# A change to a kernel

A Trainium2 kernel in raw Bass for eight cores. Each change is traced through the code before it is run; then its result is given, and at the end why.

## The inputs

From the reference program:

~~~python
kernel_name = 'mk_rec_standalone_d1_rec_r8_54cc5c'
~~~

The reference program's inputs, by name, type and shape, before any split over the cores:

~~~text
r_emb: float32 [2048, 320]
L0_rec_bn_weight: float32 [320]
L0_rec_bn_bias: float32 [320]
L0_rec_bn_mean: float32 [320]
L0_rec_bn_var: float32 [320]
L0_rec_se_w1: float32 [5, 40]
L0_rec_se_w2: float32 [40, 5]
L0_rec_w_bl: float32 [8, 8]
L0_rec_d_w1: float32 [1024, 12480]
L0_rec_d_b1: float32 [1024]
L0_rec_d_w2: float32 [512, 1024]
L0_rec_d_b2: float32 [512]
L0_rec_d_w3: float32 [1, 512]
L0_rec_d_b3: float32 [1]
~~~

## The kernel

This version passes the check below.

~~~python
import concourse.bass as bass
from concourse import mybir
CORES = 8
BATCH, FIELDS, EMB = 2048, 40, 8
ROWS = FIELDS * EMB
HID1, HID2, RED = 1024, 512, 5
BN_EPS = 1e-5
P = 128
HALF = P // 2
NB = BATCH // CORES
BTILES = NB // P
BANK = 512
HALVES = HID1 // BANK
GROUP = HALF // EMB
PHASES = 2
ROT = GROUP
KT2 = HID1 // P
PER_BANK = BANK // P
PARTS = 2
BLOCKS = [(0, 1), (2, 3), (4, 4), (1, 3), (3, 2)]
NATURAL = 3
LEFT = [(0, 1), (0, 2), (3, 2)]
LEFT_RUNS = [(1, 1, 0, 1), (0, 0, 0, 2), (1, 2, 1, 2), (0, 3, 2, 1)]
SPLIT_ROTATION = (0, 1)
CROSS = [(0, 1), (0, 2), (0, 4), (1, 3), (2, 2)]
def within_tiles():
    mine = [[("step", dl, ((ph, g), (ph, g + 1))) for dl in (1, 2, 3) for g in (0, 2)] + [("four", ph)]
            for ph in range(PHASES)]
    mixed = [("rest",)] + [("step", dl, ((0, 4), (1, 4))) for dl in (1, 2, 3)]
    return [mine[0], mixed + mine[1]]
def feature_tiles():
    tiles = []
    for ph, within in enumerate(within_tiles()):
        for c in range(ROT):
            tiles += [("cross", ph, c, j, blk) for j, blk in CROSS]
            share = -(-len(within) // (ROT - c)) if c or ph else 0
            tiles += within[:share]
            within = within[share:]
    return tiles
TILES = feature_tiles()
NT = len(TILES)
BN_COLS, WBL_COLS, MASK_COLS, SE1_COLS = 4 * len(BLOCKS), EMB, P, NATURAL * RED
HEAD = BN_COLS + WBL_COLS + MASK_COLS + SE1_COLS
WARM_UP = 10
FIRST, SECOND, THIRD, STACK = 0, 32, 64, 96
W_RAW = 6
W_RING = 4
P_RING = 4
LEFT_RING = 4
WITHIN_RING = 6
SPLIT = 3
W2_STEP = 76
W2_ROTATION = 6
BN_ORDER = [0, 1, 2, 4, 3]
SQUEEZE_AT, EXCITE_AT = 4, 8
def build():
    f32, f32r = mybir.dt.float32, mybir.dt.float32r
    ALU, ACT = mybir.AluOpType, mybir.ActivationFunctionType
    from contextlib import ExitStack
    nc = bass.Bass("TRN2", target_bir_lowering=False)
    def arg(name, shape):
        return nc.dram_tensor(name, shape, f32, kind="ExternalInput").ap()
    x_rows = arg("x_rows", (P, len(BLOCKS), NB))
    head_rows = arg("head_rows", (P, HEAD))
    identity = arg("identity", (P, P))
    se2_cols = arg("se2_cols", (RED, NATURAL * P))
    w1 = arg("w1", (NT, P, HID1))
    b1 = arg("b1", (1, HID1))
    w2 = arg("w2", (P, KT2, HID2))
    b2 = arg("b2", (1, HID2))
    w3 = arg("w3", (1, HID2))
    b3 = arg("b3", (1, 1))
    out = nc.dram_tensor("out", (BTILES, P, 1), f32, kind="ExternalOutput").ap()
    ctx = ExitStack()
    def sb(name, shape, dt=f32):
        return ctx.enter_context(nc.sbuf_tensor(name, shape, dt))
    def sem(name):
        return ctx.enter_context(nc.semaphore(name))
    wraw = sb("wraw", [P, W_RAW, HID1])
    whi = sb("whi", [P, W_RING, HID1], f32r)
    wlo = sb("wlo", [P, W_RING, HID1], f32r)
    praw = sb("praw", [P, P_RING, NB])
    phi = sb("phi", [P, P_RING, NB], f32r)
    plo = sb("plo", [P, P_RING, NB], f32r)
    v_tab = sb("v_tab", [P, PHASES, len(BLOCKS), NB])
    t_tab = sb("t_tab", [P, PHASES, NATURAL, NB])
    t_twice = sb("t_twice", [P, PHASES, 2, 2, NB])
    left = sb("left", [P, LEFT_RING, len(LEFT), NB])
    within = sb("within", [P, WITHIN_RING, 2, NB])
    w2raw = sb("w2raw", [P, KT2, HID2])
    w2hi = sb("w2hi", [P, KT2, HID2], f32r)
    w2lo = sb("w2lo", [P, KT2, HID2], f32r)
    h1 = sb("h1", [P, BTILES, HID1])
    h1hi = sb("h1hi", [P, BTILES, HALVES, BANK], f32r)
    h1lo = sb("h1lo", [P, BTILES, HALVES, BANK], f32r)
    b1s = sb("b1s", [P, HID1])
    b2s = sb("b2s", [P, HID2])
    w3s = sb("w3s", [P, HID2])
    b3s = sb("b3s", [P, 1])
    head = sb("head", [P, HEAD])
    bn = head[:, 0:BN_COLS].rearrange("p (k n) -> p k n", k=len(BLOCKS))
    wbl = head[:, BN_COLS:BN_COLS + WBL_COLS]
    mask = head[:, BN_COLS + WBL_COLS:HEAD - SE1_COLS]
    se1 = head[:, HEAD - SE1_COLS:HEAD].rearrange("p (k r) -> p k r", k=NATURAL)
    bn_work = sb("bn_work", [P, 6, len(BLOCKS)])
    diag = sb("diag", [P, P])
    idle = sb("idle", [P, BANK], mybir.dt.bfloat16)
    ident = sb("ident", [P, P])
    se2 = sb("se2", [RED, NATURAL * P])
    squeezed = sb("squeezed", [RED, NB])
    squeezed_parts = sb("squeezed_parts", [STACK, NB], f32r)
    se2_parts = sb("se2_parts", [STACK, NATURAL * P], f32r)
    y = sb("y", [P, BTILES, PARTS])
    y_bias = sb("y_bias", [P, BTILES])
    y_out = sb("y_out", [P, BTILES])
    warm = sb("warm", [1, 2])
    bank = ctx.enter_context(nc.psum_tensor("bank", [P, 8, BANK], f32))
    def h1_bank(bt, half):
        return bank[:, HALVES * bt + half, :]
    SMALL = HALVES * BTILES
    SQUEEZE = SMALL + NATURAL
    def turned_bank(half):
        return bank[:, SMALL + half, :]
    def h2_bank(bt, part):
        return h1_bank(0, 0) if bt and part else bank[:, SMALL + HALVES + bt, :]
    def h2_row(bt):
        return wraw[:, bt, 0:HID2]
    head_in, se_in, ident_in, tail_in, w2_in = (sem(n) for n in ("head_in", "se_in", "ident_in", "tail_in", "w2_in"))
    x_in = [sem(f"x_in{part}") for part in range(2)]
    warm_set, idle_set = sem("warm_set"), sem("idle_set")
    bn_step, bn_root, centred, scaled, diag_ready = (sem(n) for n in ("bn_step", "bn_root", "centred", "scaled", "diag_ready"))
    v_ready = [sem(f"v_ready{blk}") for blk in range(len(BLOCKS))]
    t_psum, t_ready = sem("t_psum"), sem("t_ready")
    squeeze_psum, squeeze_done, gate_psum, gated = (sem(n) for n in ("squeeze_psum", "squeeze_done", "gate_psum", "gated"))
    parts_cleared, squeeze_hi, squeeze_lo = sem("parts_cleared"), sem("squeeze_hi"), sem("squeeze_lo")
    right_in = sem("right_in")
    twice_in = [sem(f"twice_in{ph}") for ph in range(PHASES)]
    left_in = [sem(f"left_in{s}") for s in range(LEFT_RING)]
    within_in = [sem(f"within_in{s}") for s in range(WITHIN_RING)]
    w_in = [sem(f"w_in{s}") for s in range(W_RAW)]
    products, p_hi, p_lo = sem("products"), sem("p_hi"), sem("p_lo")
    w_hi, w_lo = sem("w_hi"), sem("w_lo")
    tile_done = sem("tile_done")
    w2_hi, w2_lo = sem("w2_hi"), sem("w2_lo")
    h1_psum, h1_ready, h1_turned, h1_hi, h1_lo = (sem(n) for n in ("h1_psum", "h1_ready", "h1_turned", "h1_hi", "h1_lo"))
    h2_psum, h2_biased, y_sum, y_biased, y_ready = (sem(n) for n in ("h2_psum", "h2_biased", "y_sum", "y_biased", "y_ready"))
    out_done = sem("out_done")
    crosses = {}
    withins = []
    for n, tile in enumerate(TILES):
        if tile[0] == "cross":
            crosses.setdefault((tile[1], tile[2]), []).append(n)
        else:
            withins.append(n)
    rotations = sorted(crosses)
    def left_dmas(ph, c):
        return 3 if c == 0 else 8 if (ph, c) == SPLIT_ROTATION else 4
    def within_dmas(tile):
        return 4 if tile[0] == "rest" else 8
    def left_slot(ph, c):
        return rotations.index((ph, c)) % LEFT_RING
    def left_count(ph, c):
        at = rotations.index((ph, c))
        return 16 * sum(left_dmas(*r) for r in rotations[at % LEFT_RING:at + 1:LEFT_RING])
    def within_slot(n):
        return withins.index(n) % WITHIN_RING
    def within_count(n):
        at = withins.index(n)
        return 16 * sum(within_dmas(TILES[m]) for m in withins[at % WITHIN_RING:at + 1:WITHIN_RING])
    def rows_of(n):
        return HALF if TILES[n][0] == "rest" else P
    def operands(n):
        tile, rows = TILES[n], rows_of(n)
        if tile[0] == "cross":
            _, ph, c, j, blk = tile
            if c == 0 and j == 0:
                t = t_tab[:, ph, 0, :] if n else bank[:, SMALL, 0:NB]
            else:
                t = left[:, left_slot(ph, c), j, :]
            return t, v_tab[:, ph, blk, :]
        return within[0:rows, within_slot(n), 0, :], within[0:rows, within_slot(n), 1, :]
    def group_rows(tab, ph, g, r0, rows):
        p0 = g % 2 * HALF + r0
        return tab[p0:p0 + rows, ph, g // 2, :]
    with ctx, nc.Block() as block:
        @block.sync
        def _(sp):
            def load_right():
                for blk in range(NATURAL, len(BLOCKS)):
                    for h, g in enumerate(BLOCKS[blk]):
                        sp.dma_start(v_tab[h * HALF:(h + 1) * HALF, 1, blk, :],
                                     group_rows(v_tab, 1, g, 0, HALF)).then_inc(right_in, 16)
            def load_twice(ph):
                for copy in range(2):
                    for odd in range(2):
                        sp.dma_start(t_twice[copy * HALF:(copy + 1) * HALF, ph, :, odd, :],
                                     t_tab[odd * HALF:(odd + 1) * HALF, ph, 0:2, :]).then_inc(twice_in[ph], 16)
            def load_left(ph, c):
                slot, signal = left_slot(ph, c), left_in[left_slot(ph, c)]
                at = rotations.index((ph, c))
                if at >= LEFT_RING:
                    sp.wait_ge(products, crosses[rotations[at - LEFT_RING]][-1] + 1)
                for h, g, j, n in LEFT_RUNS[1:] if c == 0 else LEFT_RUNS:
                    if c == 0:
                        runs = [(0, group_rows(t_tab, ph, g, 0, HALF))]
                        n, j = (1, 1) if (h, g) == (0, 0) else (n, j)
                    elif (ph, c) == SPLIT_ROTATION:
                        runs = [(0, group_rows(t_tab, ph, g, c * EMB, HALF - c * EMB)),
                                (HALF - c * EMB, group_rows(t_tab, ph, g, 0, c * EMB))]
                    else:
                        runs = [(0, t_twice[c * EMB:c * EMB + HALF, ph, g // 2, g % 2, :])]
                    for r0, src in runs:
                        rows = src.shape[0]
                        dst = left[h * HALF + r0:h * HALF + r0 + rows, slot, j:j + n, :]
                        sp.dma_start(dst, src.unsqueeze(1).to_broadcast([rows, n, NB])).then_inc(signal, 16)
            def load_within(n):
                slot, at, tile = within_slot(n), withins.index(n), TILES[n]
                signal = within_in[slot]
                if at >= WITHIN_RING:
                    sp.wait_ge(products, withins[at - WITHIN_RING] + 1)
                def move(side, p0, rows, ph, g, r0):
                    sp.dma_start(within[p0:p0 + rows, slot, side, :],
                                 group_rows((t_tab, v_tab)[side], ph, g, r0, rows)).then_inc(signal, 16)
                if tile[0] == "step":
                    straight = HALF - EMB * tile[1]
                    for h, (ph, g) in enumerate(tile[2]):
                        move(0, h * HALF, straight, ph, g, 0)
                        move(0, h * HALF + straight, HALF - straight, ph, g, 0)
                        move(1, h * HALF, straight, ph, g, HALF - straight)
                        move(1, h * HALF + straight, HALF - straight, ph, g, straight)
                else:
                    quarters = [(tile[1], g) for g in range(4)] if tile[0] == "four" else [(ph, 4) for ph in range(PHASES)]
                    for q, (ph, g) in enumerate(quarters):
                        move(0, q * HALF // 2, HALF // 2, ph, g, 0)
                        move(1, q * HALF // 2, HALF // 2, ph, g, HALF // 2)
            sp.dma_start(head[:], head_rows).then_inc(head_in, 16)
            sp.dma_start(v_tab[:, 0, 0:2, :], x_rows[:, 0:2, :]).then_inc(x_in[0], 16)
            sp.dma_start(v_tab[:, 0, 2:, :], x_rows[:, 2:, :]).then_inc(x_in[1], 16)
            sp.dma_start(se2[:], se2_cols).then_inc(se_in, 16)
            sp.wait_ge(t_ready, 2)
            load_left(0, 0)
            load_left(0, 1)
            load_twice(0)
            sp.wait_ge(twice_in[0], 64)
            sp.wait_ge(t_ready, NATURAL)
            sp.wait_ge(v_ready[0], 1)
            sp.wait_ge(v_ready[1], 1)
            sp.wait_ge(v_ready[2], 1)
            for n, tile in enumerate(TILES):
                if tile[0] != "cross":
                    load_within(n)
                elif crosses[tile[1], tile[2]][0] == n and (tile[1], tile[2]) > SPLIT_ROTATION:
                    _, ph, c, _, _ = tile
                    if (ph, c) == (1, 0):
                        sp.wait_ge(twice_in[1], 64)
                    load_left(ph, c)
                    at = rotations.index((ph, c))
                    if (ph, c) == (0, ROT - 2):
                        sp.wait_ge(gated, 2 * NATURAL)
                        load_right()
                        load_twice(1)
                    if (ph, c) == (1, 0):
                        sp.dma_start(ident[:], identity).then_inc(ident_in, 16)
                        sp.dma_start(b1s[:], b1.to_broadcast([P, HID1])).then_inc(tail_in, 16)
                        sp.dma_start(b2s[:], b2.to_broadcast([P, HID2])).then_inc(tail_in, 16)
                        sp.dma_start(w3s[:], w3.to_broadcast([P, HID2])).then_inc(tail_in, 16)
                        sp.dma_start(b3s[:], b3.to_broadcast([P, 1])).then_inc(tail_in, 16)
                    if W2_ROTATION <= at < W2_ROTATION + KT2:
                        k = at - W2_ROTATION
                        sp.dma_start(w2raw[:, k, :], w2[:, k, :]).then_inc(w2_in, 16)
            for bt in range(BTILES):
                sp.wait_ge(y_ready, bt + 1)
                sp.dma_start(out[bt], y_out[:, bt:bt + 1]).then_inc(out_done, 16)
            sp.wait_ge(out_done, 16 * BTILES)
        @block.gpsimd
        def _(pool):
            for n in range(NT):
                ahead = min(W_RAW, 3 + n // 4)
                if n >= ahead:
                    pool.wait_ge(w_lo, n - ahead + 1)
                pool.dma_start(wraw[:, n % W_RAW, :], w1[n]).then_inc(w_in[n % W_RAW], 16)
        @block.scalar
        def _(act):
            def round_w(n):
                act.wait_ge(w_in[n % W_RAW], 16 * (n // W_RAW + 1))
                if n >= W_RING:
                    act.wait_ge(tile_done, n - W_RING + 1)
                nc.scalar.activation(whi[:, n % W_RING, :], wraw[:, n % W_RAW, :], ACT.Copy).then_inc(w_hi, 1)
            def round_feature(n):
                act.wait_ge(products, n + 1)
                if n >= P_RING:
                    act.wait_ge(tile_done, n - P_RING + 1)
                rows = rows_of(n)
                nc.scalar.activation(phi[0:rows, n % P_RING, :], praw[0:rows, n % P_RING, :], ACT.Copy).then_inc(p_hi, 1)
            def copy_t(blk):
                act.wait_ge(t_psum, blk + 1)
                nc.scalar.activation(t_tab[:, 0, blk, :], bank[:, SMALL + blk, 0:NB], ACT.Copy).then_inc(t_ready, 1)
            def normalize(blk):
                act.wait_ge(centred, BN_ORDER.index(blk) + 1)
                act.wait_ge(scaled, 1)
                x = v_tab[:, 0, blk, :]
                nc.scalar.activation(x, x, ACT.Identity, scale=bn_work[:, 5, blk:blk + 1],
                                     bias=bn[:, blk, 1:2]).then_inc(v_ready[blk], 1)
            act.wait_ge(warm_set, 1)
            nc.scalar.activation(warm[:, 1:2], warm[:, 0:1], ACT.Sqrt)
            act.wait_ge(bn_step, 1)
            nc.scalar.activation(bn_work[:, 1, :], bn_work[:, 0, :], ACT.Sqrt).then_inc(bn_root, 1)
            round_w(0)
            normalize(2)
            act.wait_ge(products, 1)
            copy_t(0)
            copy_t(1)
            round_w(1)
            normalize(4)
            round_feature(1)
            copy_t(2)
            normalize(3)
            for n in range(2, NT):
                round_w(n)
                round_feature(n)
                if n == SQUEEZE_AT + 1:
                    act.wait_ge(parts_cleared, 2)
                    act.wait_ge(se_in, 16)
                    for at in (FIRST, SECOND):
                        nc.scalar.activation(se2_parts[at:at + RED, :], se2[:], ACT.Copy).then_inc(squeeze_hi, 1)
                    act.wait_ge(squeeze_done, 1)
                    for at in (FIRST, THIRD):
                        nc.scalar.activation(squeezed_parts[at:at + RED, :], squeezed[:], ACT.Copy).then_inc(squeeze_hi, 1)
                if n == W2_STEP - 1:
                    nc.scalar.activation(warm[:, 1:2], warm[:, 0:1], ACT.Sigmoid)
                if 0 <= n - W2_STEP < KT2:
                    k = n - W2_STEP
                    if k == 0:
                        act.wait_ge(w2_in, 16 * KT2)
                    nc.scalar.activation(w2hi[:, k, :], w2raw[:, k, :], ACT.Copy).then_inc(w2_hi, 1)
            for bt in range(BTILES):
                for half in range(HALVES):
                    act.wait_ge(h1_turned, HALVES * bt + half + 1)
                    nc.scalar.activation(h1hi[:, bt, half, :], turned_bank(half), ACT.Relu).then_inc(h1_hi, 1)
            for bt in range(BTILES):
                act.wait_ge(y_biased, bt + 1)
                act.wait_ge(y_sum, PARTS * (bt + 1))
                nc.scalar.activation(y_out[:, bt:bt + 1], y[:, bt, 1:2], ACT.Sigmoid, bias=y_bias[:, bt:bt + 1]).then_inc(y_ready, 1)
        @block.vector
        def _(dve):
            def product(n):
                tile, rows = TILES[n], rows_of(n)
                if tile[0] == "cross":
                    _, ph, c, j, blk = tile
                    if c == 0 and j == 0:
                        if n == 0:
                            dve.wait_ge(t_psum, 1)
                        elif ph == 0:
                            dve.wait_ge(t_ready, 1)
                    else:
                        dve.wait_ge(left_in[left_slot(ph, c)], left_count(ph, c))
                    if ph == 0:
                        dve.wait_ge(v_ready[blk], 1)
                    elif blk >= NATURAL:
                        dve.wait_ge(right_in, 64)
                else:
                    dve.wait_ge(within_in[within_slot(n)], within_count(n))
                if n >= P_RING:
                    dve.wait_ge(p_lo, n - P_RING + 1)
                a, b = operands(n)
                nc.vector.tensor_tensor(praw[0:rows, n % P_RING, :], a, b, ALU.mult).then_inc(products, 1)
            def split_w(n):
                dve.wait_ge(w_hi, n + 1)
                nc.vector.tensor_tensor(wlo[:, n % W_RING, :], wraw[:, n % W_RAW, :], whi[:, n % W_RING, :].bitcast(f32),
                                        ALU.subtract).then_inc(w_lo, 1)
            def split_feature(n):
                rows, slot = rows_of(n), n % P_RING
                dve.wait_ge(p_hi, n + 1)
                dst = phi[HALF:P, slot, :] if rows == HALF else plo[:, slot, :]
                nc.vector.tensor_tensor(dst, praw[0:rows, slot, :], phi[0:rows, slot, :].bitcast(f32),
                                        ALU.subtract).then_inc(p_lo, 1)
            def squeeze():
                dve.wait_ge(squeeze_psum, 1)
                nc.vector.tensor_scalar(squeezed[:], bank[0:RED, SQUEEZE, 0:NB], 1.0 / EMB, 0.0, ALU.mult, ALU.max)\
                    .then_inc(squeeze_done, 1)
            def split_squeeze():
                dve.wait_ge(squeeze_hi, 4)
                nc.vector.tensor_tensor(se2_parts[THIRD:THIRD + RED, :], se2[:], se2_parts[FIRST:FIRST + RED, :].bitcast(f32),
                                        ALU.subtract).then_inc(squeeze_lo, 1)
                nc.vector.tensor_tensor(squeezed_parts[SECOND:SECOND + RED, :], squeezed[:],
                                        squeezed_parts[FIRST:FIRST + RED, :].bitcast(f32), ALU.subtract).then_inc(squeeze_lo, 1)
            def gate(blk):
                dve.wait_ge(gate_psum, blk + 1)
                for tab in (v_tab, t_tab):
                    nc.vector.scalar_tensor_tensor(tab[:, 1, blk, :], bank[:, SMALL + blk, 0:NB], 0.0, tab[:, 0, blk, :],
                                                   ALU.max, ALU.mult).then_inc(gated, 1)
            var_eps, root, inv, sq, corr, scale = (bn_work[:, i, :] for i in range(6))
            nc.vector.memset(idle[:], 0.0).then_inc(idle_set, 1)
            nc.vector.memset(warm[:], 1.0).then_inc(warm_set, 1)
            nc.vector.memset(squeezed_parts[:].bitcast(f32), 0.0).then_inc(parts_cleared, 1)
            nc.vector.memset(se2_parts[:].bitcast(f32), 0.0).then_inc(parts_cleared, 1)
            def centre(blk):
                x = v_tab[:, 0, blk, :]
                nc.vector.tensor_scalar(x, x, bn[:, blk, 2:3], bn[:, blk, 0:1], ALU.subtract, ALU.mult).then_inc(centred, 1)
            def normalize(blk):
                x = v_tab[:, 0, blk, :]
                nc.vector.tensor_scalar(x, x, scale[:, blk:blk + 1], bn[:, blk, 1:2], ALU.mult, ALU.add).then_inc(v_ready[blk], 1)
            dve.wait_ge(head_in, 16)
            nc.vector.tensor_scalar(var_eps, bn[:, :, 3], BN_EPS, None, ALU.add).then_inc(bn_step, 1)
            nc.vector.tensor_tensor(diag[:].rearrange("p (i d) -> p i d", d=EMB),
                                    mask.rearrange("p (i d) -> p i d", d=EMB),
                                    wbl.unsqueeze(1).to_broadcast([P, P // EMB, EMB]), ALU.mult).then_inc(diag_ready, 1)
            dve.wait_ge(bn_root, 1)
            nc.vector.reciprocal(inv, root).then_inc(bn_step, 1)
            dve.wait_ge(bn_step, 2)
            nc.vector.tensor_tensor(sq, inv, var_eps, ALU.mult).then_inc(bn_step, 1)
            dve.wait_ge(x_in[0], 16)
            centre(0)
            dve.wait_ge(bn_step, 3)
            nc.vector.scalar_tensor_tensor(corr, sq, -0.5, inv, ALU.mult, ALU.mult).then_inc(bn_step, 1)
            centre(1)
            dve.wait_ge(bn_step, 4)
            nc.vector.scalar_tensor_tensor(scale, corr, 1.5, inv, ALU.add, ALU.mult).then_inc(scaled, 1)
            dve.wait_ge(scaled, 1)
            dve.wait_ge(centred, 2)
            normalize(0)
            normalize(1)
            dve.wait_ge(x_in[1], 16)
            centre(2)
            dve.wait_ge(v_ready[TILES[0][4]], 1)
            dve.wait_ge(t_psum, 1)
            nc.vector.tensor_tensor(phi[:, 0, :], *operands(0), ALU.mult).then_inc(p_hi, 1)
            product(0)
            centre(4)
            dve.wait_ge(products, 1)
            split_feature(0)
            split_w(0)
            product(1)
            for n in range(1, NT):
                if 1 < n < NT - 1:
                    product(n + 1)
                split_w(n)
                split_feature(n)
                if n == 1:
                    centre(3)
                    product(2)
                if n == SQUEEZE_AT:
                    squeeze()
                if n == SQUEEZE_AT + 2:
                    split_squeeze()
                if EXCITE_AT < n <= EXCITE_AT + NATURAL:
                    gate(n - EXCITE_AT - 1)
                if 0 <= n - W2_STEP < KT2:
                    k = n - W2_STEP
                    dve.wait_ge(w2_hi, k + 1)
                    nc.vector.tensor_tensor(w2lo[:, k, :], w2raw[:, k, :], w2hi[:, k, :].bitcast(f32),
                                            ALU.subtract).then_inc(w2_lo, 1)
            dve.wait_ge(tail_in, 64)
            for bt in range(BTILES):
                for half in range(HALVES):
                    cols = slice(half * BANK, (half + 1) * BANK)
                    dve.wait_ge(h1_psum, HALVES * bt + half + 1)
                    nc.vector.tensor_tensor(h1[:, bt, cols], h1_bank(bt, half), b1s[:, cols], ALU.add).then_inc(h1_ready, 1)
                for half in range(HALVES):
                    dve.wait_ge(h1_hi, HALVES * bt + half + 1)
                    nc.vector.scalar_tensor_tensor(h1lo[:, bt, half, :], turned_bank(half), 0.0,
                                                   h1hi[:, bt, half, :].bitcast(f32), ALU.max, ALU.subtract).then_inc(h1_lo, 1)
            for bt in range(BTILES):
                for part in range(PARTS):
                    cols = slice(part * HID2 // PARTS, (part + 1) * HID2 // PARTS)
                    row = h2_row(bt)[:, cols]
                    at = PARTS * bt + part
                    dve.wait_ge(h2_psum, at + 1)
                    nc.vector.tensor_tensor(row, h2_bank(bt, part)[:, cols], b2s[:, cols], ALU.add).then_inc(h2_biased, 1)
                    dve.wait_ge(h2_biased, at + 1)
                    nc.vector.scalar_tensor_tensor(row, row, 0.0, w3s[:, cols], ALU.max, ALU.mult,
                                                   accum_out=y[:, bt, part:part + 1]).then_inc(y_sum, 1)
                    if part == 0:
                        dve.wait_ge(y_sum, at + 1)
                        nc.vector.tensor_tensor(y_bias[:, bt:bt + 1], y[:, bt, 0:1], b3s[:], ALU.add).then_inc(y_biased, 1)
        @block.tensor
        def _(pe):
            def squeeze(blk):
                pe.wait_ge(v_ready[blk], 1)
                rows = HALF if blk == NATURAL - 1 else P
                return nc.tensor.matmul(bank[0:RED, SQUEEZE, 0:NB], se1[0:rows, blk, :], v_tab[0:rows, 0, blk, :],
                                        start=blk == 0, stop=blk == NATURAL - 1)
            def excite():
                pe.wait_ge(squeeze_lo, 2)
                pe.wait_ge(t_ready, NATURAL)
                for blk in range(NATURAL):
                    nc.tensor.matmul(bank[:, SMALL + blk, 0:NB], se2_parts[:, blk * P:(blk + 1) * P], squeezed_parts[:],
                                     start=True, stop=True).then_inc(gate_psum, 1)
            def layer1_first():
                cols = [slice(bt * P, (bt + 1) * P) for bt in range(BTILES)]
                def products(p_part, w_part, start):
                    for bt in range(BTILES):
                        for h in range(HALVES):
                            last = nc.tensor.matmul(h1_bank(bt, h), p_part[:, 0, cols[bt]], w_part[:, 0, h * BANK:(h + 1) * BANK],
                                                    start=start, stop=False)
                    return last
                products(phi, whi, True)
                pe.wait_ge(p_lo, 1)
                products(plo, whi, False)
                pe.wait_ge(w_lo, 1)
                return products(phi, wlo, False)
            def layer1(n, bt):
                slot, ws = n % P_RING, n % W_RING
                cols = slice(bt * P, (bt + 1) * P)
                whole, lo = phi[:, slot, cols], plo[:, slot, cols]
                final = n == NT - 1
                w = [[part[:, ws, h * BANK:(h + 1) * BANK] for h in range(HALVES)] for part in (whi, wlo)]
                if rows_of(n) == HALF:
                    for h in range(HALVES):
                        nc.tensor.matmul(h1_bank(bt, h), whole, w[0][h], start=False, stop=False)
                    for h in range(HALVES):
                        last = nc.tensor.matmul(h1_bank(bt, h), phi[0:HALF, slot, cols], wlo[0:HALF, ws, h * BANK:(h + 1) * BANK],
                                                start=False, stop=False)
                    return last
                if final:
                    for h in range(HALVES):
                        nc.tensor.matmul(h1_bank(bt, h), whole, w[0][h], start=False, stop=False)
                        nc.tensor.matmul(h1_bank(bt, h), whole, w[1][h], start=False, stop=False)
                        last = nc.tensor.matmul(h1_bank(bt, h), lo, w[0][h], start=False, stop=True)
                        last.then_inc(h1_psum, 1)
                    return None
                for h in range(HALVES):
                    nc.tensor.matmul(h1_bank(bt, h), whole, w[0][h], start=False, stop=False)
                pe.wait_ge(w_lo, n + 1)
                for h in range(HALVES):
                    nc.tensor.matmul(h1_bank(bt, h), whole, w[1][h], start=False, stop=False)
                pe.wait_ge(p_lo, n + 1)
                for h in range(HALVES):
                    last = nc.tensor.matmul(h1_bank(bt, h), lo, w[0][h], start=False, stop=False)
                return last
            def tile_ready(n):
                pe.wait_ge(w_hi, n + 1)
                pe.wait_ge(p_hi, n + 1)
                if rows_of(n) == HALF or n == NT - 1:
                    pe.wait_ge(w_lo, n + 1)
                    pe.wait_ge(p_lo, n + 1)
            def turn(bt):
                pe.wait_ge(ident_in, 16)
                for half in range(HALVES):
                    pe.wait_ge(h1_ready, HALVES * bt + half + 1)
                    if bt:
                        pe.wait_ge(h1_lo, HALVES * (bt - 1) + half + 1)
                    for q in range(PER_BANK):
                        k = half * PER_BANK + q
                        last = nc.tensor.transpose(turned_bank(half)[:, q * P:(q + 1) * P], h1[:, bt, k * P:(k + 1) * P], ident[:])
                    last.then_inc(h1_turned, 1)
            def layer2(bt, half, part, cols):
                pe.wait_ge(h1_lo, HALVES * bt + half + 1)
                for q in range(PER_BANK):
                    k = half * PER_BANK + q
                    hi, lo = (part[:, bt, half, q * P:(q + 1) * P] for part in (h1hi, h1lo))
                    dst = h2_bank(bt, part)[:, cols]
                    nc.tensor.matmul(dst, hi, w2hi[:, k, cols], start=k == 0, stop=False)
                    nc.tensor.matmul(dst, hi, w2lo[:, k, cols], start=False, stop=False)
                    last = nc.tensor.matmul(dst, lo, w2hi[:, k, cols], start=False, stop=k == KT2 - 1)
                return last
            def project(blk):
                pe.wait_ge(v_ready[blk], 1)
                nc.tensor.matmul(bank[:, SMALL + blk, 0:NB], diag[:], v_tab[:, 0, blk, :], start=True, stop=True).then_inc(t_psum, 1)
            pe.wait_ge(idle_set, 1)
            for _ in range(WARM_UP):
                nc.tensor.matmul(bank[:, SQUEEZE, :], idle[:, 0:P], idle[:], start=True, stop=True)
            pe.wait_ge(diag_ready, 1)
            project(0)
            project(1)
            squeeze(0)
            squeeze(1)
            for n in range(NT - SPLIT):
                tile_ready(n)
                if n:
                    layer1(n, 0)
                    layer1(n, 1).then_inc(tile_done, 1)
                else:
                    layer1_first().then_inc(tile_done, 1)
                    project(2)
                    squeeze(2).then_inc(squeeze_psum, 1)
                if n == EXCITE_AT:
                    excite()
            for n in range(NT - SPLIT, NT):
                tile_ready(n)
                layer1(n, 0)
            pe.wait_ge(w2_lo, KT2)
            pe.wait_ge(gated, 2 * NATURAL)
            for n in range(NT - SPLIT, NT):
                if n == NT - 1:
                    turn(0)
                layer1(n, 1)
            whole = slice(0, HID2)
            layer2(0, 0, 0, whole)
            turn(1)
            layer2(0, 1, 0, whole).then_inc(h2_psum, PARTS)
            for part in range(PARTS):
                cols = slice(part * HID2 // PARTS, (part + 1) * HID2 // PARTS)
                for half in range(HALVES):
                    last = layer2(1, half, part, cols)
                last.then_inc(h2_psum, 1)
    return nc
def feature_columns():
    import itertools
    import numpy as np
    pair = {p: n for n, p in enumerate(itertools.combinations(range(FIELDS), 2))}
    def columns(phase, i, j):
        first = ((0 if phase else len(pair)) + pair[i, j]) * EMB
        return list(range(first, first + EMB))
    order = []
    for tile in TILES:
        rows = []
        if tile[0] == "cross":
            _, phase, c, j, blk = tile
            for h in range(2):
                for r in range(GROUP):
                    rows += columns(phase, GROUP * LEFT[j][h] + (r + c) % GROUP, GROUP * BLOCKS[blk][h] + r)
        elif tile[0] == "step":
            delta = tile[1]
            for phase, g in tile[2]:
                for r in range(GROUP - delta):
                    rows += columns(phase, GROUP * g + r, GROUP * g + r + delta)
                for r in range(delta):
                    rows += columns(phase, GROUP * g + r, GROUP * g + r + GROUP - delta)
        else:
            for phase, g in ([(tile[1], g) for g in range(4)] if tile[0] == "four" else [(ph, 4) for ph in range(PHASES)]):
                for r in range(GROUP // 2):
                    rows += columns(phase, GROUP * g + r, GROUP * g + r + GROUP // 2)
            if tile[0] == "rest":
                rows = rows + rows
        order.append(rows)
    return np.array(order)
def kernel(**inputs):
    import numpy as np
    from concourse.bass_utils import run_bass_kernel_spmd
    def get(name):
        return np.asarray(inputs["L0_rec_" + name])
    def by_block(a):
        groups = a.reshape(-1, HALF, a.shape[1])
        return groups[np.array(BLOCKS)].reshape(len(BLOCKS), P, -1).transpose(1, 0, 2)
    bn = np.stack([get("bn_weight"), get("bn_bias"), get("bn_mean"), get("bn_var")], axis=1)
    field_of = np.arange(P) // EMB
    shared = {
        "head_rows": np.concatenate([by_block(bn).reshape(P, BN_COLS),
                                     np.tile(get("w_bl").T, (P // EMB, 1)),
                                     (field_of[:, None] == field_of[None, :]).astype(np.float32),
                                     by_block(np.repeat(get("se_w1").T, EMB, axis=0))[:, 0:NATURAL].reshape(P, SE1_COLS)], axis=1),
        "identity": np.eye(P, dtype=np.float32),
        "se2_cols": by_block(np.repeat(get("se_w2"), EMB, axis=0))[:, 0:NATURAL].transpose(2, 1, 0).reshape(RED, NATURAL * P),
        "w1": get("d_w1").T[feature_columns()],
        "b1": get("d_b1").reshape(1, HID1),
        "w2": get("d_w2").T.reshape(KT2, P, HID2).transpose(1, 0, 2),
        "b2": get("d_b2").reshape(1, HID2),
        "w3": get("d_w3").reshape(1, HID2),
        "b3": get("d_b3").reshape(1, 1),
    }
    shared = {n: np.ascontiguousarray(a) for n, a in shared.items()}
    xT = np.asarray(inputs["r_emb"]).T
    in_maps = [dict(shared, x_rows=np.ascontiguousarray(by_block(xT[:, c * NB:(c + 1) * NB]))) for c in range(CORES)]
    ran = run_bass_kernel_spmd(build(), in_maps, core_ids=list(range(CORES)))
    return np.concatenate([ran.results[c]["out"].reshape(NB, 1) for c in range(CORES)])
~~~

## The check

Each version is built for the chip and then run in the instruction-level simulator with its race detector on. The run must end, and the outputs must be finite and agree with the reference within bounds. A version can fail by a data race, a semaphore race, a deadlock, NaN or inf, wrong values, a read of memory that it has not written, or a refusal by the build. The simulator fills memory that was never written with NaN and refuses most reads of bytes that still belong to an earlier tile.

## Change 1, to the kernel above

~~~diff
--- before.py
+++ after.py
@@ -19,10 +19,12 @@
 PARTS = 2
 BLOCKS = [(0, 1), (2, 3), (4, 4), (1, 3), (3, 2)]
 NATURAL = 3
-LEFT = [(0, 1), (0, 2), (3, 2)]
+LEFT = [(0, 1), (0, 2), (3, 2), (2, 3)]
+SHIFTED = 3
 LEFT_RUNS = [(1, 1, 0, 1), (0, 0, 0, 2), (1, 2, 1, 2), (0, 3, 2, 1)]
 SPLIT_ROTATION = (0, 1)
 CROSS = [(0, 1), (0, 2), (0, 4), (1, 3), (2, 2)]
+CROSS_IN_PLACE = [(0, 1), (0, 2), (0, 4), (1, 3), (3, 2)]
 def within_tiles():
     mine = [[("step", dl, ((ph, g), (ph, g + 1))) for dl in (1, 2, 3) for g in (0, 2)] + [("four", ph)]
             for ph in range(PHASES)]
@@ -32,7 +34,7 @@
     tiles = []
     for ph, within in enumerate(within_tiles()):
         for c in range(ROT):
-            tiles += [("cross", ph, c, j, blk) for j, blk in CROSS]
+            tiles += [("cross", ph, c, j, blk) for j, blk in (CROSS if c else CROSS_IN_PLACE)]
             share = -(-len(within) // (ROT - c)) if c or ph else 0
             tiles += within[:share]
             within = within[share:]
@@ -85,7 +87,7 @@
     v_tab = sb("v_tab", [P, PHASES, len(BLOCKS), NB])
     t_tab = sb("t_tab", [P, PHASES, NATURAL, NB])
     t_twice = sb("t_twice", [P, PHASES, 2, 2, NB])
-    left = sb("left", [P, LEFT_RING, len(LEFT), NB])
+    left = sb("left", [P, LEFT_RING, SHIFTED, NB])
     within = sb("within", [P, WITHIN_RING, 2, NB])
     w2raw = sb("w2raw", [P, KT2, HID2])
     w2hi = sb("w2hi", [P, KT2, HID2], f32r)
@@ -153,15 +155,16 @@
         else:
             withins.append(n)
     rotations = sorted(crosses)
+    shifted = [r for r in rotations if r[1]]
     def left_dmas(ph, c):
-        return 3 if c == 0 else 8 if (ph, c) == SPLIT_ROTATION else 4
+        return 8 if (ph, c) == SPLIT_ROTATION else 4
     def within_dmas(tile):
         return 4 if tile[0] == "rest" else 8
     def left_slot(ph, c):
-        return rotations.index((ph, c)) % LEFT_RING
+        return shifted.index((ph, c)) % LEFT_RING
     def left_count(ph, c):
-        at = rotations.index((ph, c))
-        return 16 * sum(left_dmas(*r) for r in rotations[at % LEFT_RING:at + 1:LEFT_RING])
+        at = shifted.index((ph, c))
+        return 16 * sum(left_dmas(*r) for r in shifted[at % LEFT_RING:at + 1:LEFT_RING])
     def within_slot(n):
         return withins.index(n) % WITHIN_RING
     def within_count(n):
@@ -173,8 +176,10 @@
         tile, rows = TILES[n], rows_of(n)
         if tile[0] == "cross":
             _, ph, c, j, blk = tile
-            if c == 0 and j == 0:
-                t = t_tab[:, ph, 0, :] if n else bank[:, SMALL, 0:NB]
+            if n == 0:
+                t = bank[:, SMALL, 0:NB]
+            elif c == 0:
+                t = t_tab[:, ph, 0 if j == 0 else 1, :]
             else:
                 t = left[:, left_slot(ph, c), j, :]
             return t, v_tab[:, ph, blk, :]
@@ -197,14 +202,12 @@
                                      t_tab[odd * HALF:(odd + 1) * HALF, ph, 0:2, :]).then_inc(twice_in[ph], 16)
             def load_left(ph, c):
                 slot, signal = left_slot(ph, c), left_in[left_slot(ph, c)]
-                at = rotations.index((ph, c))
+                at = shifted.index((ph, c))
                 if at >= LEFT_RING:
-                    sp.wait_ge(products, crosses[rotations[at - LEFT_RING]][-1] + 1)
-                for h, g, j, n in LEFT_RUNS[1:] if c == 0 else LEFT_RUNS:
-                    if c == 0:
-                        runs = [(0, group_rows(t_tab, ph, g, 0, HALF))]
-                        n, j = (1, 1) if (h, g) == (0, 0) else (n, j)
-                    elif (ph, c) == SPLIT_ROTATION:
+                    sp.wait_ge(products, crosses[shifted[at - LEFT_RING]][-1] + 1)
+                for h, g, j, n in LEFT_RUNS:
+                    if (ph, c) == SPLIT_ROTATION:
+                        sp.wait_ge(t_ready, g // 2 + 1)
                         runs = [(0, group_rows(t_tab, ph, g, c * EMB, HALF - c * EMB)),
                                 (HALF - c * EMB, group_rows(t_tab, ph, g, 0, c * EMB))]
                     else:
@@ -234,26 +237,27 @@
                         move(0, q * HALF // 2, HALF // 2, ph, g, 0)
                         move(1, q * HALF // 2, HALF // 2, ph, g, HALF // 2)
             sp.dma_start(head[:], head_rows).then_inc(head_in, 16)
-            sp.dma_start(v_tab[:, 0, 0:2, :], x_rows[:, 0:2, :]).then_inc(x_in[0], 16)
             sp.dma_start(v_tab[:, 0, 2:, :], x_rows[:, 2:, :]).then_inc(x_in[1], 16)
             sp.dma_start(se2[:], se2_cols).then_inc(se_in, 16)
-            sp.wait_ge(t_ready, 2)
-            load_left(0, 0)
             load_left(0, 1)
             load_twice(0)
-            sp.wait_ge(twice_in[0], 64)
             sp.wait_ge(t_ready, NATURAL)
             sp.wait_ge(v_ready[0], 1)
             sp.wait_ge(v_ready[1], 1)
             sp.wait_ge(v_ready[2], 1)
+            load_within(withins[0])
+            sp.wait_ge(twice_in[0], 64)
+            load_left(0, 2)
             for n, tile in enumerate(TILES):
                 if tile[0] != "cross":
-                    load_within(n)
-                elif crosses[tile[1], tile[2]][0] == n and (tile[1], tile[2]) > SPLIT_ROTATION:
+                    if n != withins[0]:
+                        load_within(n)
+                elif crosses[tile[1], tile[2]][0] == n:
                     _, ph, c, _, _ = tile
-                    if (ph, c) == (1, 0):
+                    if (ph, c) == (1, 1):
                         sp.wait_ge(twice_in[1], 64)
-                    load_left(ph, c)
+                    if c and (ph, c) > (0, 2):
+                        load_left(ph, c)
                     at = rotations.index((ph, c))
                     if (ph, c) == (0, ROT - 2):
                         sp.wait_ge(gated, 2 * NATURAL)
@@ -276,6 +280,8 @@
         def _(pool):
             for n in range(NT):
                 ahead = min(W_RAW, 3 + n // 4)
+                if 1 <= n <= 2:
+                    pool.wait_ge(x_in[n - 1], 16)
                 if n >= ahead:
                     pool.wait_ge(w_lo, n - ahead + 1)
                 pool.dma_start(wraw[:, n % W_RAW, :], w1[n]).then_inc(w_in[n % W_RAW], 16)
@@ -301,15 +307,15 @@
                 x = v_tab[:, 0, blk, :]
                 nc.scalar.activation(x, x, ACT.Identity, scale=bn_work[:, 5, blk:blk + 1],
                                      bias=bn[:, blk, 1:2]).then_inc(v_ready[blk], 1)
+            act.dma_start(v_tab[:, 0, 0:2, :], x_rows[:, 0:2, :]).then_inc(x_in[0], 16)
             act.wait_ge(warm_set, 1)
             nc.scalar.activation(warm[:, 1:2], warm[:, 0:1], ACT.Sqrt)
             act.wait_ge(bn_step, 1)
             nc.scalar.activation(bn_work[:, 1, :], bn_work[:, 0, :], ACT.Sqrt).then_inc(bn_root, 1)
             round_w(0)
-            normalize(2)
-            act.wait_ge(products, 1)
             copy_t(0)
             copy_t(1)
+            normalize(2)
             round_w(1)
             normalize(4)
             round_feature(1)
@@ -347,11 +353,11 @@
                 tile, rows = TILES[n], rows_of(n)
                 if tile[0] == "cross":
                     _, ph, c, j, blk = tile
-                    if c == 0 and j == 0:
-                        if n == 0:
-                            dve.wait_ge(t_psum, 1)
-                        elif ph == 0:
-                            dve.wait_ge(t_ready, 1)
+                    if n == 0:
+                        dve.wait_ge(t_psum, 1)
+                    elif c == 0:
+                        if ph == 0:
+                            dve.wait_ge(t_ready, 1 if j == 0 else 2)
                     else:
                         dve.wait_ge(left_in[left_slot(ph, c)], left_count(ph, c))
                     if ph == 0:
@@ -362,6 +368,14 @@
                     dve.wait_ge(within_in[within_slot(n)], within_count(n))
                 if n >= P_RING:
                     dve.wait_ge(p_lo, n - P_RING + 1)
+                if tile[0] == "cross" and tile[2] == 0 and tile[3] == 1:
+                    if ph == 0:
+                        dve.wait_ge(v_ready[len(BLOCKS) - 1], 1)
+                    for h in range(2):
+                        last = nc.vector.tensor_tensor(praw[h * HALF:(h + 1) * HALF, n % P_RING, :], t_tab[0:HALF, ph, h, :],
+                                                       v_tab[0:HALF, ph, NATURAL + h, :], ALU.mult)
+                    last.then_inc(products, 1)
+                    return
                 a, b = operands(n)
                 nc.vector.tensor_tensor(praw[0:rows, n % P_RING, :], a, b, ALU.mult).then_inc(products, 1)
             def split_w(n):
@@ -409,36 +423,33 @@
             nc.vector.reciprocal(inv, root).then_inc(bn_step, 1)
             dve.wait_ge(bn_step, 2)
             nc.vector.tensor_tensor(sq, inv, var_eps, ALU.mult).then_inc(bn_step, 1)
-            dve.wait_ge(x_in[0], 16)
-            centre(0)
             dve.wait_ge(bn_step, 3)
             nc.vector.scalar_tensor_tensor(corr, sq, -0.5, inv, ALU.mult, ALU.mult).then_inc(bn_step, 1)
-            centre(1)
             dve.wait_ge(bn_step, 4)
             nc.vector.scalar_tensor_tensor(scale, corr, 1.5, inv, ALU.add, ALU.mult).then_inc(scaled, 1)
-            dve.wait_ge(scaled, 1)
-            dve.wait_ge(centred, 2)
-            normalize(0)
-            normalize(1)
-            dve.wait_ge(x_in[1], 16)
-            centre(2)
+            dve.wait_ge(x_in[0], 16)
+            for blk in range(2):
+                centre(blk)
+                dve.wait_ge(scaled, 1)
+                dve.wait_ge(centred, blk + 1)
+                normalize(blk)
             dve.wait_ge(v_ready[TILES[0][4]], 1)
             dve.wait_ge(t_psum, 1)
             nc.vector.tensor_tensor(phi[:, 0, :], *operands(0), ALU.mult).then_inc(p_hi, 1)
             product(0)
-            centre(4)
             dve.wait_ge(products, 1)
             split_feature(0)
+            dve.wait_ge(x_in[1], 16)
+            centre(2)
             split_w(0)
+            centre(4)
             product(1)
+            centre(3)
             for n in range(1, NT):
-                if 1 < n < NT - 1:
-                    product(n + 1)
                 split_w(n)
                 split_feature(n)
-                if n == 1:
-                    centre(3)
-                    product(2)
+                if n < NT - 1:
+                    product(n + 1)
                 if n == SQUEEZE_AT:
                     squeeze()
                 if n == SQUEEZE_AT + 2:
@@ -563,8 +574,6 @@
             pe.wait_ge(diag_ready, 1)
             project(0)
             project(1)
-            squeeze(0)
-            squeeze(1)
             for n in range(NT - SPLIT):
                 tile_ready(n)
                 if n:
@@ -573,6 +582,8 @@
                 else:
                     layer1_first().then_inc(tile_done, 1)
                     project(2)
+                    squeeze(0)
+                    squeeze(1)
                     squeeze(2).then_inc(squeeze_psum, 1)
                 if n == EXCITE_AT:
                     excite()
~~~

### Trace

1. The hunks in order.
   - Constants: `LEFT` gains `(2, 3)`, and `SHIFTED = 3` and `CROSS_IN_PLACE` are new. Rotation 0 of each phase uses the new list.
   - `left` is sized by `SHIFTED`. The slot and count helpers index `shifted` (rotations with c > 0).
   - `operands`: c == 0 reads `t_tab` block 0 or 1; tile 0 still reads `bank[:, SMALL, 0:NB]`.
   - `load_left` loses its c == 0 branch and waits on `t_ready` per group.
   - sync: the x load of blocks 0 and 1 leaves, the prologue is reordered, and `load_within(withins[0])` and `load_left(0, 2)` go ahead.
   - gpsimd: w1 loads 1 and 2 wait on `x_in`.
   - scalar: it issues the x DMA; `act.wait_ge(products, 1)` is gone, and `normalize(2)` follows the copies.
   - vector: a two-instruction product for c == 0, j == 1; reordered centring; `product(n + 1)` after the splits.
   - tensor: `squeeze(0)` and `squeeze(1)` move after tile 0.

2. Do the values of rotation 0 still match `feature_columns`? Tiles 0 to 4 are (0,1), (0,2), (0,4), (1,3), (3,2).
   - Tile 3 wants groups (0, 2) against `BLOCKS[3]` = (1, 3). The split product takes `t_tab[0:HALF, ph, 0]` = group 0 with `v_tab[0:HALF, ph, 3]` = group 1. It then takes `t_tab[0:HALF, ph, 1]` = group 2 with `v_tab[0:HALF, ph, 4]`, the top of (3, 2), which is group 3.
   - Tile 4 uses `t_tab[:, ph, 1]` = (2, 3) with block 2, as `LEFT[3]` says.
   The values agree.

3. Is the split product legal and signalled? Both inputs start at partition 0, so the two-quadrant input rule is not engaged. The output starts at 0 and then 64. Only the second instruction increments `products`; the Trainium skill states VectorE is strict FIFO, and ACT waits for n + 1. In phase 0 it waits for `v_ready[3]`, `v_ready[4]` and `t_ready` 2. In phase 1, `right_in` 64 covers both copied blocks, and the `t_tab` gates ran on this engine dozens of waits earlier. Nothing fails here.

4. Does the left ring hold? `shifted` is (0,1)..(0,7),(1,1)..(1,7). (0,1) takes slot 0 with 8 DMAs, count 128. (0,5) is index 4, slot 0 again; its load waits for the last product of (0,1) and its count is 128 + 64 = 192. (1,1) is index 7, slot 3, behind (0,4). The last, (1,7), is index 13, slot 1. j reaches 2 at most when c > 0, so three columns suffice. This is sound.

5. Are the sync sources ready? `load_left(0, 1)` takes groups 1, 0, 2, 3 with waits `t_ready` 1, 1, 2, 2; `load_twice(0)` therefore follows 2. `load_within(withins[0])` follows `t_ready` 3 and `v_ready` 0 to 2. `load_left(0, 2)` follows `twice_in[0]` 64. At (1,1) the wait for `twice_in[1]` 64 comes after `load_twice(1)` was issued at (0,6). No unwritten read appears.

6. Can the start deadlock? DVE scales, then centres and normalizes 0 and 1. PE projects 0 and 1. DVE writes `phi` slot 0, `product(0)`, `split_feature(0)`, `centre(2)` (centred = 3), `split_w(0)`, `centre(4)` (4). ACT's `normalize(2)` needs centred 3, after its two copies, which need only `t_psum` 1 and 2. `product(1)` then meets `v_ready[2]` and `t_ready` 1. `normalize(4)` needs 4. `round_feature(1)` needs products 2. `copy_t(2)` needs `project(2)`, which follows tile 0 on PE and `v_ready[2]`. `normalize(3)` needs centred 5, from `centre(3)` before the loop. `product(3)` follows. Every wait has an earlier producer.

7. Does the loop run? At n = 1: `split_w(1)`, `split_feature(1)`, `product(2)`; at n = 40, `product(41)` follows with `p_lo` 38 already past. At n = NT - 2 the last product is issued, and at NT - 1 none. ACT's `round_feature(n)` needs products n + 1, issued one trip earlier. `squeeze_psum` is raised after tile 0 on PE, and DVE waits for it at n = 4. PE's warm-up and squeezes share bank 7 in queue order. The gpsimd waits on `x_in` are met by DMAs that depend on nothing. No cycle exists.

8. What did the removed `act.wait_ge(products, 1)` protect? `SMALL` is 2 × 2 = 4. ACT now runs `round_w(0)`, then `copy_t(0)`: wait `t_psum` 1, read `bank[:, SMALL + blk, 0:NB]`, which is bank 4, all 128 partitions. DVE waits `v_ready[1]` and `t_psum` 1, then reads bank 4 in `nc.vector.tensor_tensor(phi[:, 0, :], *operands(0), ALU.mult)` and again in `product(0)`, because `if n == 0: t = bank[:, SMALL, 0:NB]` stays.

9. Is there any other order between those reads? Before the copy, ACT waits for `warm_set`, `bn_step` 1, `w_in[0]` and `t_psum` 1; none comes after the DVE reads. DVE, before its reads, waits for nothing that `copy_t(0)` raises: `t_ready` is first awaited in `product(1)`. In the old code products 1 came after both DVE reads, so the copy followed them. Now both engines are released by the same `t_psum` 1.

10. Does a pair of reads matter? The Trainium skill's PSUM page says two engines on one bank and quadrant at once raise `PSUM_COLLISION`, reads against reads included, and that ScalarE read with VectorE read was measured to do so, with wrong data for the readers. Here all four quadrants coincide. The overlap is likely in time: DVE does two 256-column reads starting from the signal that also frees ACT, unless `w_in[0]` arrives late. Elsewhere the code orders such pairs: `h1lo` waits for `h1_hi` before reading `turned_bank`.

11. Other bank pairs: bank 5 is read by ACT alone at `copy_t(1)`; `excite` writes banks 4 to 6 after `squeeze_lo` 2 and `t_ready` 3, so both early readers are past. These close.

12. Weighing: indices, ring counts, semaphores and progress hold. The fault is the unordered pair on bank 4, made by dropping one wait while tile 0 still reads PSUM. The remaining doubt is whether the check counts two reads as a conflict. The forecast is a PSUM bank conflict between ACT's `copy_t(0)` and DVE's tile 0 products.

Verdict before the run: it fails with a data race (chance of passing: 30 in 100).

### Result

The version failed with a data race.

~~~text
PsumBankConflict: PSUM bank conflict (core 0): DVE READ(bank) and the earlier Activation READ(bank) both use PSUM bank 4, partitions 0-31, and nothing orders them: the earlier instruction is Activation instruction #5 and engine DVE is only synchronized with Activation instructions through #3.
Prior Instruction I-519 : ACT Activation out=[dt.float32@t_tab_set:[[1536, 128], [1, 256]]] in=[dt.float32@bank_set+2048:[[4096, 128], [1, 256]], 0, 1, 0] func=ActivationFunctionType.Copy  update:S[t_ready]++1
Current Instruction I-1168 : DVE TensorTensor out=[dt.float32r@phi_set:[[1024, 128], [1, 256]]] in=[dt.float32@bank_set+2048:[[4096, 128], [1, 256]], dt.float32@v_tab_set+256:[[2560, 128], [1, 256]]] op=AluOpType.mult  update:S[p_hi]++1
~~~

## Trying a fix

Steps 8 to 10 found this fault: I-519 is `copy_t(0)` reading bank 4, and I-1168 is DVE's first tile 0 read, into `phi`. The deleted `act.wait_ge(products, 1)` ordered both DVE reads before that copy; restoring it alone keeps the new order of `normalize(2)`.

~~~diff
--- before.py
+++ after.py
@@ -314,4 +314,5 @@
             nc.scalar.activation(bn_work[:, 1, :], bn_work[:, 0, :], ACT.Sqrt).then_inc(bn_root, 1)
             round_w(0)
+            act.wait_ge(products, 1)
             copy_t(0)
             copy_t(1)
~~~

`products` reaches 1 only at `product(0)`, behind the `phi` read, so both DVE reads of bank 4 precede the copy. Those reads need `v_ready[1]` and `t_psum` 1, neither of which depends on ACT work after the wait, so no cycle forms. Bank 5 is read only by ACT there. The remaining risk is a fault hidden later, mainly around the two-part product or the reordered loads; recounting finds none. Chance of passing: 90 in 100.

The patched version passed the check.

The run confirms that the restored wait orders the reads of bank 4 and that no second fault stops the check; the patched version was not run on a chip. It cures the fault. ACT's queue also holds `copy_t(1)` behind `products` 1, though it does not touch bank 4, so its overlap with DVE's reads for tile 0 is given up. `normalize(2)` loses no such overlap: it needs `centred` 3, and `centre(2)` follows `product(0)` on DVE. A DVE wait on `t_ready` 1 before its first bank 4 read is another place, untested.

## Why change 1 failed

The rule is the Trainium skill's PSUM page's: accesses by two engines to one bank and quadrant need an order between them, reads included. Before the change, `product(0)`, the later of DVE's two reads, raised `products`, and ACT waited for it ahead of `copy_t(0)`. On a chip the harm comes when the reads overlap in time; that overlap was not run.

The trace in hindsight. The forecast was right. Steps 8 and 9 decided it and hold: the dropped wait on `products`, then the search showing no other order between the bank 4 reads. Step 10's "The overlap is likely in time" rests on a guess at timing; the detector's message needs only the missing order. Step 12's doubt, whether two reads count as a conflict, is settled: both accesses in the message are READ(bank). The message prints partitions 0-31, while step 10 names all four quadrants; both operands span 128 partitions, so the step holds. The trace named no second fault, and the patched version showed none.

To carry over. When a change drops a wait or moves a copy out of PSUM, list every engine that still reads or writes that bank and find the wait that orders each cross-engine pair in a shared quadrant, two reads included. If copies that raise one counter are reordered, recount each wait on it.
